# A change to a kernel

A Trainium2 kernel in raw Bass. Each change is traced through the code before it is run; then its result is given, and at the end why.

## The inputs

The reference program's inputs, by name, type and shape:

~~~text
x: float32 [32, 64, 256]
ctx_512: float32 [32, 64, 64]
L0_attn_conv_w: float32 [256, 1, 4]
L0_attn_conv_b: float32 [256]
L0_attn_x_proj_w: float32 [160, 256]
L0_attn_dt_proj_w: float32 [256, 128]
L0_attn_dt_proj_b: float32 [256]
L0_attn_A_log: float32 [256, 16]
L0_attn_D_param: float32 [256]
L0_xattn_Wq: float32 [2048, 256]
L0_xattn_w_kc_q: float32 [16, 128, 192]
L0_xattn_w_kc_kv: float32 [16, 128, 64]
L0_xattn_W_qr: float32 [16, 192, 64]
L0_xattn_W_kr: float32 [16, 64, 64]
L0_xattn_Wo: float32 [256, 2048]
L0_ffn_gate_w: float32 [8, 256]
L0_ffn_w1: float32 [8, 256, 176]
L0_ffn_w2: float32 [8, 176, 256]
L0_ffn_w3: float32 [8, 256, 176]
L0_ffn_sw1: float32 [256, 176]
L0_ffn_sw2: float32 [176, 256]
L0_ffn_sw3: float32 [256, 176]
~~~

## The kernel

This version passes the check below. Parts that the changes do not touch are left out, as marked.

~~~python
import numpy as np
import concourse.bass as bass
import concourse.mybir as mybir
from contextlib import ExitStack
P = 128
D = 256
KD = D // P
T_ALL, SEQ = 2048, 64
GT = 512
NG = T_ALL // GT
TT = GT // P
NB = GT // SEQ
NBP = NB // 2
NS, RANK, TAPS = 16, 128, 4
H, DC, DQ, R = 16, 64, 192, 64
HP = H // 2
QT = 2 * DQ // P
E, HID = 8, 176
MT = -(-((E + 1) * HID) // P)
RING = 3
LOG_FLOOR = 1e-38
EPS = 1e-5
UNITS = [0, 0, 0, 0, 0, 2, 2, 2] + [1, 1, 1, 0, 1, 1, 0, 1, 1, 0, 1, 1, 1]
TAIL_AT = (1, 5)
assert len(UNITS) == HP + MT and sum(UNITS) == NS
def states(step, ahead):
    first = sum(UNITS[:step])
    return range(first, first + UNITS[step]) if ahead else range(0)
LN_PARTS = (1, 1, 2)
def ln_var(k):
    return 2 * TT // LN_PARTS[k] + 2
def ln_out(k):
    return 3 * TT // LN_PARTS[k] + 6
CONV_N = KD * TAPS
SP_M, SP_DT, SP_N = 1, 12, 13
SMALL = 1 / 64
SPLIT_N = 4
UNIT_N = 4
TAIL_YT, TAIL_X1, TAIL_N = 2, 4, 4
KV_N = 5
PROD_N = 2 * QT
SM_MAX, SM_N = 1, 2
POOL_ADDS = (5, 10, 14)
DOWN_LAG = 6
GATE_N = 29
FFN_N = 2
def before(g, per, s, depth):
    return g * per + max(0, s + 1 - depth)
CREDIT = {"sync": {"out_done": 16},
          "tensor": dict.fromkeys(["pe_hu", "pe_ctx", "pe_sc", "pe_w2", "pe_qp", "pe_at", "pe_comb",
                                   "pe_qb"], 1),
          "scalar": dict.fromkeys(["act_g", "act_hq", "act_b", "act_c"], 1),
          "gpsimd": dict.fromkeys(["pool_at", "pool_act", "pool_hc", "kv"], 1),
          "vector": dict.fromkeys(["x2_ready", "ffn", "unit", "tail", "y_add"], 1)}
CREDIT_OF = {name: c for names in CREDIT.values() for name, c in names.items()}
class Sems(dict):
    def at(self, name, n):
        return self[name], n + CREDIT_OF.get(name, 0)
class Steps:
    def __init__(self, eng, s, name, per):
        self.eng, self.s, self.name, self.per, self.k, self.base = eng, s, name, per, 0, 0
    def start(self, round_):
        assert self.k in (0, self.per), (self.k, self.per)
        self.base, self.k = round_ * self.per, 0
        return self
    def mark(self, instruction):
        self.k += 1
        instruction.then_inc(self.s[self.name], 1)
    def at(self, k):
        return self.s.at(self.name, self.base + k)
    def link(self, instruction):
        self.mark(instruction)
        self.eng.wait_ge(*self.at(self.k))
def build(nc, a, out):
    f32, bf16 = mybir.dt.float32, mybir.dt.bfloat16
    ALU, ACT, AX = mybir.AluOpType, mybir.ActivationFunctionType, mybir.AxisListType
    ctx = ExitStack()
    with ctx:
        def sb(name, shape, dt=f32):
            return ctx.enter_context(nc.sbuf_tensor(name, shape, dt))
        def sem(name):
            return ctx.enter_context(nc.semaphore(name))
        ident = sb("ident", [P, P])
        sel_bc = sb("sel_bc", [96, 2 * NS, P], bf16)
        sel_comb = sb("sel_comb", [96, MT, P], bf16)
# ... lines 86 to 93 left out
        dtw = sb("dtw", [RANK, D])
        gate_w = sb("gate_w", [P, KD, E])
        prio = sb("prio", [P, E])
        minus_half = sb("minus_half", [P, TT])
        wf = sb("wf", [P, KD, H * DQ])
        n_mat = sb("n_mat", [P, HP, 2, 4, DC])
        u_mat = sb("u_mat", [P, HP, D])
        w2 = sb("w2", [P, MT, D])
        w13 = sb("w13", [P, RING, 2, KD, P])
        x_raw = sb("x_raw", [P, TT, D])
        x1 = sb("x1", [P, TT, D])
        x2 = sb("x2", [P, TT, D])
        ln_stats = [sb(f"ln_stats{k}", [P, TT, 6]) for k in range(3)]
        ln_mv = [sb(f"ln_mv{k}", [P, TT, 2]) for k in range(3)]
        ln_s = [sb(f"ln_s{k}", [P, 3, TT]) for k in range(3)]
        conv_in = sb("conv_in", [P, KD, NB, SEQ + TAPS - 1])
        xc = sb("xc", [P, KD, GT])
# ... lines 111 to 138 left out
        at = [0]
# ... lines 140 to 160 left out
        x3t = part(KD * GT).rearrange("p (k n) -> p k n", k=KD)
        th_f = part(2 * GT).rearrange("p (k n) -> p k n", k=2)
        xn3 = region[:, 0:TT * D].rearrange("p (t d) -> p t d", t=TT)
# ... lines 164 to 168 left out
        comb_t = sb("comb_t", [96, GT], bf16)
        bank = [ctx.enter_context(nc.psum_tensor(f"bank{i}", [P, GT], f32)) for i in range(8)]
        px, y_ps = bank[0], [bank[1], bank[2]]
        q_ps, r2, r3 = [bank[3], bank[4], bank[5]], bank[6], bank[7]
        hu_ps = [bank[3], bank[4], bank[5]]
        x3_ps = [bank[5], bank[6]]
# ... lines 175 to 186 left out
        LN_SEM = [("ln1", "pow1"), ("ln2", "pow2"), ("ln3", "pow3")]
        @block.sync
        def _(sp):
            for name, c in CREDIT["sync"].items():
                sp.sem_inc(s[name], c)
            def load(name, dst, src):
                sp.dma_start(dst, src).then_inc(s[name], 16)
            def load_x(g):
                sp.wait_ge(*s.at("tail", g * TAIL_N))
                load("ld_x", x_raw[:, :, :], a["x"][bass.ds(g * GT, GT), :].rearrange("(n p) d -> p n d", p=P))
            def load_ctx(g):
                sp.wait_ge(*s.at("kv", g * KV_N))
                src = a["ctx"][bass.ds(g * GT, GT), :].rearrange("(b l) d -> l b d", l=SEQ)
                for dup in range(2):
                    load("ld_c", kr[dup * SEQ:(dup + 1) * SEQ, :, :], src)
            def stream_w13(g):
                for m in range(MT):
                    sp.wait_ge(*s.at("pe_hu", before(g, MT, m, RING)))
                    load(f"ld_w13_{m % RING}", w13[:, m % RING], a["w13"][m])
            load_x(0)
# ... lines 207 to 229 left out
            def store(g):
                sp.wait_ge(*s.at("x2_ready", (g + 1) * 4))
                sp.dma_start(out[bass.ds(g * GT, GT), :].rearrange("(n p) d -> p n d", p=P),
                             x2[:, :, :]).then_inc(s["out_done"], 16)
# ... lines 234 to 242 left out
        def _(pool):
# ... lines 244 to 256 left out
            def rstd(k, g):
                dve_sem, pool_sem = LN_SEM[k]
                for part_ in range(LN_PARTS[k]):
                    ts = slice(part_ * TT // LN_PARTS[k], (part_ + 1) * TT // LN_PARTS[k])
                    pool.wait_ge(*s.at(dve_sem, (g * LN_PARTS[k] + part_) * ln_out(k) + ln_var(k)))
                    nc.gpsimd.tensor_tensor(ln_s[k][:, 1, ts], ln_s[k][:, 0, ts], minus_half[:, ts],
                                            ALU.pow).then_inc(s[pool_sem], 1)
# ... lines 264 to 278 left out
            def unit(g, n):
                pool.wait_ge(*s.at("unit", (g * NS + n) * UNIT_N + 4))
                pool.wait_ge(*s.at("act_c", g * NS + n + 1))
                if n:
                    pool.wait_ge(*s.at("y_add", g * (NS - 1) + n - 1))
                else:
                    pool.wait_ge(*s.at("tail", g * TAIL_N))
                c = c_sb[:, n % 2:n % 2 + 1, :].to_broadcast([P, KD, GT])
                nc.gpsimd.tensor_tensor(hc[:, :, :] if n else y[:, :, :], h[:, :, :], c,
                                        ALU.mult).then_inc(s["pool_hc"], 1)
                if n in POOL_ADDS:
                    pool.wait_ge(*s.at("pool_hc", g * NS + n + 1))
                    nc.gpsimd.tensor_tensor(y[:, :, :], y[:, :, :], hc[:, :, :], ALU.add).then_inc(s["y_add"], 1)
            def norm(g, p):
                n = g * HP + p
                pool.wait_ge(*s.at("softmax", n * SM_N + SM_N))
                pool.wait_ge(*s.at("pe_at", n))
                inv = sm_s[:, 2, :].unsqueeze(2).to_broadcast([P, NB, SEQ])
                nc.gpsimd.tensor_tensor(sh, ex, inv, ALU.mult).then_inc(s["pool_at"], 1)
            def ffn_tile(g, m):
                n = g * MT + m
                pool.wait_ge(*s.at("ffn", (n + 1) * FFN_N))
                pool.wait_ge(*s.at("act_g", n + 1))
                nc.gpsimd.tensor_tensor(act_h[:, m, :], th_f[:, m % 2, :], gw[:, m % 2, :],
                                        ALU.mult).then_inc(s["pool_act"], 1)
# ... lines 304 to 328 left out
        def _(act):
            for name, c in CREDIT["scalar"].items():
                act.sem_inc(s[name], c)
            def evict(dst, src, name):
                nc.scalar.activation(dst, src, ACT.Copy).then_inc(s[name], 1)
            act.wait_ge(*s.at("ld_mix", 7 * 16))
            nc.scalar.activation(a_neg[:, :, :], a_neg[:, :, :], ACT.Exp).then_inc(s["a_ready"], 1)
            def front_conv_in(g):
                act.wait_ge(*s.at("pe_x1t", g + 1))
                for k in range(KD):
                    evict(conv_in[:, k, :, TAPS - 1:], y_ps[k][:, :].rearrange("p (b t) -> p b t", b=NB),
                          "act_conv_in")
            def front_tanh(g):
                act.wait_ge(*s.at("conv", (g + 1) * CONV_N))
                nc.scalar.activation(th_c, acc[:, :, :], ACT.Tanh).then_inc(s["act_tanh"], 1)
            def front_proj(g):
                act.wait_ge(*s.at("pe_proj", 2 * g + 1))
                evict(dt_raw, px[:, :], "act_dt_raw")
                act.wait_ge(*s.at("pe_proj", 2 * g + 2))
                evict(bc_hi[:, :], y_ps[0][0:96, :], "act_bc_hi")
                evict(bc_parts[0:32, :], y_ps[0][0:32, :], "act_bc_part")
            def front_z(g):
                act.wait_ge(*s.at("pe_z", g + 1))
                for k in range(KD):
                    nc.scalar.activation(zs[:, k, :], y_ps[k][:, :], ACT.Identity,
                                         bias=dt_b[:, k:k + 1]).then_inc(s["act_z"], 1)
            def front_log(g):
                act.wait_ge(*s.at("softplus", g * SP_N + SP_M))
                nc.scalar.activation(sp_e[:, :, :], sp_e[:, :, :], ACT.Exp).then_inc(s["act_e"], 1)
                act.wait_ge(*s.at("act_e", g + 1))
                nc.scalar.activation(sp_ln[:, :, :], sp_e[:, :, :], ACT.Ln, bias=1.0).then_inc(s["act_ln"], 1)
            def decay(g, n):
                act.wait_ge(*s.at("unit", before(g, NS, n, 2) * UNIT_N))
                act.wait_ge(*s.at("softplus", g * SP_N + SP_DT))
                for k in range(KD):
                    dst = da[:, n % 2, k, :].rearrange("p (b t) -> p b t", b=NB)[:, :, 1:]
                    src = dt_[:, k, :].rearrange("p (b t) -> p b t", b=NB)[:, :, 1:]
                    nc.scalar.activation(dst, src, ACT.Exp, scale=a_neg[:, k, n:n + 1]).then_inc(s["act_da"], 1)
            def take_b(g, n):
                act.wait_ge(*s.at("pe_b", g * NS + n + 1))
                act.wait_ge(*s.at("unit", before(g, NS, n, 2) * UNIT_N))
                evict(b_sb[:, n % 2, :], y_ps[0][:, :], "act_b")
            def take_c(g, n):
                act.wait_ge(*s.at("pe_c", g * NS + n + 1))
                act.wait_ge(*s.at("pool_hc", before(g, NS, n, 2)))
                evict(c_sb[:, n % 2, :], px[:, :], "act_c")
            def fetch(g, n):
                take_b(g, n)
                decay(g, n)
                take_c(g, n)
            def tail_hq(g):
                act.wait_ge(*s.at("pe_x2t", g + 1))
                act.wait_ge(*s.at("pe_qb", g * HP * QT))
                for k in range(KD):
                    evict(hq[:, k, :], tail_ps[k][:, :], "act_hq")
            def keys(g):
                act.wait_ge(*s.at("pe_kv", g + 1))
                act.wait_ge(*s.at("pe_sc", g * HP))
                for k, b in enumerate((q_ps[1], r3)):
                    evict(kb[:, 4 * k:4 * k + 4, :], b[:, :].rearrange("p (b c) -> p b c", c=P), "act_kb")
            def pair_qp(g, p):
                n = g * HP + p
                act.wait_ge(*s.at("pe_qp", n + 1))
                act.wait_ge(*s.at("pe_sc", n))
                evict(qp, r2[:, :], "act_qp")
            def pair_at(g, p):
                n = g * HP + p
                act.wait_ge(*s.at("pe_at", n + 1))
                act.wait_ge(*s.at("pe_ctx", n))
                evict(at_t, r3[:, :].rearrange("p (b s) -> p b s", b=NBP), "act_at")
            def pair_exp(g, p):
                n = g * HP + p
# ... lines 401 to 406 left out
            def pair_ctx(g, p):
                n = g * HP + p
                act.wait_ge(*s.at("pe_ctx", n + 1))
                if p == 0:
                    act.wait_ge(*s.at("pe_w2", g))
                evict(ctx_t[:, p, :], r3[:, :], "act_ctx")
            def ffn_tile(g, m):
                n = g * MT + m
                act.wait_ge(*s.at("pe_hu", n + 1))
                act.wait_ge(*s.at("pool_act", before(g, MT, m, 2)))
                nc.scalar.activation(th_f[:, m % 2, :], hu_ps[2 * m % 3][:, :], ACT.Tanh,
                                     scale=0.5).then_inc(s["act_tf"], 1)
            def ffn_gate(g, m):
                n = g * MT + m
                act.wait_ge(*s.at("pe_g", n + 1))
                act.wait_ge(*s.at("pool_act", before(g, MT, m, 2)))
                evict(gw[:, m % 2, :], r3[:, :], "act_g")
            act.wait_ge(*s.at("a_ready", 1))
            nc.scalar.mul(a_neg[:, :, :], a_neg[:, :, :], -1.0).then_inc(s["a_ready"], 1)
            act.wait_ge(*s.at("a_ready", 2))
            front_conv_in(0)
            front_tanh(0)
            front_proj(0)
            front_z(0)
            front_log(0)
            def fold_query(hd):
                act.wait_ge(*s.at("pe_prep1", hd + 1))
                for k in range(KD):
                    evict(wf[:, k, hd * DQ:(hd + 1) * DQ], bank[3 + hd % 2][:, k * DQ:(k + 1) * DQ], "prep1_out")
            def fold_pair(p):
                act.wait_ge(*s.at("pe_prep2", p + 1))
                for c in range(2):
                    src = bank[3 + 2 * c + p % 2][:, 0:4 * DC].rearrange("p (b d) -> p b d", b=4)
                    evict(n_mat[:, p, c, 0:4:3, :], src[:, 0:4:3, :], "prep2_out")
                    for b, rows in ((1, slice(0, SEQ)), (2, slice(SEQ, P))):
                        evict(n_mat[rows, p, c, b, :], src[rows, b, :], "prep2_out")
                act.wait_ge(*s.at("pe_prep3", p + 1))
                evict(u_mat[:, p, :], bank[7][:, 0:D], "prep3_out")
            act.wait_ge(*s.at("mem_set", 8))
            fetch(0, 0)
            for n in range(NS):
                if n < NS // 4:
                    for hd in range(4 * n, 4 * n + 4):
                        fold_query(hd)
                if n >= NS // 2:
                    fold_pair(n - NS // 2)
                if n + 1 < NS:
                    fetch(0, n + 1)
            tail_hq(0)
            keys(0)
            def body(g, ahead):
                for p in range(HP):
                    now = states(p, ahead)
                    pair_qp(g, p)
                    if ahead and p == 1:
                        front_tanh(g + 1)
                    if ahead and p == 2:
                        front_proj(g + 1)
                    if ahead and p == 3:
                        front_z(g + 1)
                    for n in now[:1]:
                        take_b(g + 1, n)
                    if p:
                        pair_at(g, p - 1)
                    for n in now[:1]:
                        take_c(g + 1, n)
                    pair_exp(g, p)
                    if ahead and p == 0:
                        front_conv_in(g + 1)
                    for n in now[:1]:
                        decay(g + 1, n)
                    for n in now[1:]:
                        take_b(g + 1, n)
                    if p:
                        pair_ctx(g, p - 1)
                    for n in now[1:]:
                        take_c(g + 1, n)
                        decay(g + 1, n)
                    if ahead and p == 3:
                        front_log(g + 1)
                pair_at(g, HP - 1)
                pair_ctx(g, HP - 1)
                act.wait_ge(*s.at("pe_x3t", 2 * g + 2))
                for k in range(KD):
                    evict(x3t[:, k, :], x3_ps[k][:, :], "act_x3t")
                act.wait_ge(*s.at("pe_logit", g + 1))
                nc.scalar.activation(gt[0][:, :, :], r3[:, 0:TT * E].rearrange("p (t e) -> p t e", e=E),
                                     ACT.Exp, scale=-1.0).then_inc(s["act_ge"], 1)
                for m in range(MT):
                    now = states(HP + m, ahead)
                    for n in now:
                        take_b(g + 1, n)
                    ffn_tile(g, m)
                    if m == 1:
                        act.wait_ge(*s.at("pe_comb", g + 1))
                        evict(comb_t[:, :], r3[0:96, :], "act_comb")
                    if m:
                        ffn_gate(g, m - 1)
                    for n in now:
                        take_c(g + 1, n)
                        decay(g + 1, n)
                ffn_gate(g, MT - 1)
                if ahead:
                    tail_hq(g + 1)
                    keys(g + 1)
            with act.Fori(0, NG - 1) as i:
                body(i, True)
            body(NG - 1, False)
        @block.vector
        def _(dve):
            for name, c in CREDIT["vector"].items():
                dve.sem_inc(s[name], c)
            V = nc.vector
            dve.wait_ge(*s.at("ld_mix", 7 * 16))
            V.tensor_scalar(conv_w[:, :, :], conv_w[:, :, :], 0.5, None, ALU.mult).then_inc(s["conv_scaled"], 1)
            V.tensor_scalar(conv_b, conv_b, 0.5, None, ALU.mult).then_inc(s["conv_scaled"], 1)
            dve.wait_ge(*s.at("conv_scaled", 2))
            dve.wait_ge(*s.at("mem_set", 8))
            ln = [Steps(dve, s, LN_SEM[k][0], ln_out(k)) for k in range(3)]
            def layernorm(k, g, x, xn, part_=0):
                st, mv, w = ln_stats[k], ln_mv[k], ln_s[k]
                n = g * LN_PARTS[k] + part_
                tiles = range(part_ * TT // LN_PARTS[k], (part_ + 1) * TT // LN_PARTS[k])
                ts = slice(tiles[0], tiles[-1] + 1)
                step = ln[k].start(n)
                for t in tiles:
                    step.mark(V.bn_stats(st[:, t, :], x[:, t, :]))
                dve.wait_ge(*step.at(len(tiles)))
                step.mark(V.memset(w[:, 2, ts], 0.0))
                for t in tiles:
                    step.mark(V.bn_aggr(mv[:, t, :], st[:, t, :]))
                dve.wait_ge(*step.at(2 * len(tiles) + 1))
                step.mark(V.tensor_scalar(w[:, 0, ts], mv[:, ts, 1], EPS, None, ALU.add))
                dve.wait_ge(*s.at(LN_SEM[k][1], n + 1))
                step.link(V.tensor_tensor(w[:, 2, ts], w[:, 1, ts], w[:, 1, ts], ALU.mult))
                step.link(V.tensor_tensor(w[:, 2, ts], w[:, 2, ts], w[:, 0, ts], ALU.mult))
                step.link(V.tensor_scalar(w[:, 2, ts], w[:, 2, ts], -0.5, 1.5, ALU.mult, ALU.add))
                step.link(V.tensor_tensor(w[:, 1, ts], w[:, 2, ts], w[:, 1, ts], ALU.mult))
                for t in tiles:
                    step.mark(V.tensor_scalar(xn[:, t, :], x[:, t, :], mv[:, t, 0:1], w[:, 1, t:t + 1],
                                              ALU.subtract, ALU.mult))
            def front_ln(g):
                dve.wait_ge(*s.at("ld_x", (g + 1) * 16))
                layernorm(0, g, x_raw, xn1)
# ... lines 551 to 565 left out
            def front_silu(g):
                dve.wait_ge(*s.at("act_tanh", g + 1))
                V.scalar_tensor_tensor(out=xc[:, :, :], in0=th_c, scalar=1.0, in1=acc[:, :, :],
                                       op0=ALU.add, op1=ALU.mult).then_inc(s["xc_ready"], 1)
# ... lines 570 to 579 left out
            def front_abs(g):
                soft.start(g)
                dve.wait_ge(*s.at("act_z", (g + 1) * KD))
                soft.mark(V.scalar_tensor_tensor(out=sp_e[:, :, :], in0=zs, scalar=-1.0, in1=zs,
                                                 op0=ALU.mult, op1=ALU.min))
# ... lines 585 to 607 left out
            def add_y(g, n):
                if n and n not in POOL_ADDS:
                    dve.wait_ge(*s.at("pool_hc", g * NS + n + 1))
                    dve.wait_ge(*s.at("y_add", g * (NS - 1) + n - 1))
                    V.tensor_tensor(y[:, :, :], y[:, :, :], hc[:, :, :], ALU.add).then_inc(s["y_add"], 1)
            def unit(g, n):
                steps.start(g * NS + n)
                dve.wait_ge(*s.at("act_b", g * NS + n + 1))
                b = b_sb[:, n % 2:n % 2 + 1, :].to_broadcast([P, KD, GT])
                steps.mark(V.tensor_tensor(v[:, :, :], u[:, :, :], b, ALU.mult))
                dve.wait_ge(*s.at("act_da", (g * NS + n + 1) * KD))
                d3 = da[:, n % 2].rearrange("p k (b t) -> p (k b) t", b=NB)[:, :, 1:]
                steps.mark(V.tensor_scalar(d3, d3, LOG_FLOOR, None, ALU.max))
                dve.wait_ge(*steps.at(1))
                steps.mark(V.tensor_scalar(v[:, :, :], v[:, :, :], LOG_FLOOR, None, ALU.max))
                if n:
                    add_y(g, n - 1)
                dve.wait_ge(*steps.at(3))
                dve.wait_ge(*s.at("pool_hc", before(g, NS, n, 1)))
                steps.link(V.tensor_tensor_scan(h[:, :, :].rearrange("p k t -> p (k t)"),
                                                da[:, n % 2].rearrange("p k t -> p (k t)"),
                                                v[:, :, :].rearrange("p k t -> p (k t)"),
                                                0.0, ALU.mult, ALU.add))
# ... lines 631 to 663 left out
            def softmax_inv(g, p):
                n = g * HP + p
                dve.wait_ge(*s.at("act_ex", (n + 1) * NB))
                dve.wait_ge(*s.at("pool_at", n))
                sm.mark(V.reciprocal(sm_s[:, 2, :], sm_s[:, 1, :]))
            gate = Steps(dve, s, "gate", GATE_N)
            def route(g):
                gate.start(g)
                tiny = lambda k: g_s[:, k, :]
                wide = lambda k: g_s[:, k, :].unsqueeze(2).to_broadcast([P, TT, E])
                pr = prio[:, :].unsqueeze(1).to_broadcast([P, TT, E])
                step, tt = gate.link, V.tensor_tensor
                dve.wait_ge(*s.at("act_ge", g + 1))
                step(V.tensor_scalar(gt[1][:, :, :], gt[0][:, :, :], 1.0, None, ALU.add))
                step(V.reciprocal(gt[2][:, :, :], gt[1][:, :, :]))
                left = gt[2]
                for k, hot in ((0, gt[3]), (1, gt[4])):
                    step(V.tensor_reduce(tiny(k), left[:, :, :], axis=AX.X, op=ALU.max))
                    step(tt(hot[:, :, :], left[:, :, :], wide(k), ALU.is_equal))
                    step(tt(hot[:, :, :], hot[:, :, :], pr, ALU.mult))
                    step(V.tensor_reduce(tiny(2), hot[:, :, :], axis=AX.X, op=ALU.max))
                    step(tt(hot[:, :, :], hot[:, :, :], wide(2), ALU.is_equal))
                    if k == 0:
                        step(V.scalar_tensor_tensor(out=gt[5][:, :, :], in0=hot[:, :, :], scalar=-2.0,
                                                    in1=left[:, :, :], op0=ALU.mult, op1=ALU.add))
                        left = gt[5]
                step(tt(tiny(3), tiny(0), tiny(1), ALU.add))
                step(V.tensor_scalar(tiny(3), tiny(3), 1e-20, None, ALU.add))
                step(V.reciprocal(tiny(4), tiny(3)))
                for k in range(2):
                    step(tt(tiny(5 + k), tiny(k), tiny(4), ALU.mult))
                    step(V.tensor_scalar(tiny(5 + k), tiny(5 + k), 1.25, None, ALU.mult))
                    step(tt(gt[3 + k][:, :, :], gt[3 + k][:, :, :], wide(5 + k), ALU.mult))
                step(tt(gt[6][:, :, :], gt[3][:, :, :], gt[4][:, :, :], ALU.add))
                step(V.tensor_copy(g_bf[:, 0], gt[6][:, :, :]))
                step(tt(gt[1][:, :, :], gt[6][:, :, :], g_bf[:, 0], ALU.subtract))
                dve.wait_ge(*s.at("pe_comb", g))
                gate_hi = V.tensor_copy(comb[:, :, 0:E], g_bf[:, 0])
                gate.mark(gate_hi)
                gate.link(V.tensor_copy(g_bf[:, 1], gt[1][:, :, :]))
                return tt
            def route_parts(g):
                gate.mark(V.tensor_copy(comb[:, :, 32:32 + E], g_bf[:, 1]))
                gate.mark(V.tensor_tensor(comb[:, :, 64:64 + E], gt[1][:, :, :], g_bf[:, 1], ALU.subtract))
            f = Steps(dve, s, "ffn", FFN_N)
            def ffn_tile(g, m):
                f.start(g * MT + m)
                dve.wait_ge(*s.at("act_tf", g * MT + m + 1))
                hb, ub = hu_ps[2 * m % 3], hu_ps[(2 * m + 1) % 3]
                th = th_f[:, m % 2, :]
                f.link(V.scalar_tensor_tensor(out=th, in0=th, scalar=1.0, in1=hb[:, :], op0=ALU.add, op1=ALU.mult))
                f.mark(V.tensor_tensor(th, th, ub[:, :], ALU.mult))
# ... lines 716 to 725 left out
            def body(g, ahead):
# ... lines 727 to 729 left out
                for p in range(HP):
                    softmax_max(g, p)
                    if p + 1 < HP:
                        products(g, p + 1)
                    if ahead and p == 1:
                        front_silu(g + 1)
                    if ahead and p == 2:
                        front_split(g + 1)
                    if ahead and p == 3:
                        front_abs(g + 1)
                    if ahead and p == 4:
                        front_log1p(g + 1)
                    softmax_inv(g, p)
                    if ahead and p == 0:
                        front_conv(g + 1)
                    if ahead and p == 4:
                        front_dt(g + 1)
                    for n in states(p, ahead):
                        unit(g + 1, n)
                dve.wait_ge(*s.at("out_done", g * 16))
                for j in range(2):
                    dve.wait_ge(*s.at("pe_wo", 2 * g + j + 1))
                    V.tensor_tensor(x2[:, 2 * j:2 * j + 2, :], x1[:, 2 * j:2 * j + 2, :],
                                    q_ps[j][:, :].rearrange("p (t d) -> p t d", t=2),
                                    ALU.add).then_inc(s["x2_ready"], 1)
                    dve.wait_ge(*s.at("x2_ready", g * 4 + j + 1))
                    layernorm(2, g, x2, xn3, j)
                route(g)
                route_parts(g)
                for m in range(MT):
                    ffn_tile(g, m)
                    for n in states(HP + m, ahead):
                        unit(g + 1, n)
                if ahead:
                    tail(g + 1)
                dve.wait_ge(*s.at("pe_w2", g + 1))
                for j, b in enumerate(w2_ps):
                    V.tensor_tensor(x2[:, 2 * j:2 * j + 2, :], x2[:, 2 * j:2 * j + 2, :],
                                    b[:, :].rearrange("p (t d) -> p t d", t=2), ALU.add).then_inc(s["x2_ready"], 1)
            with dve.Fori(0, NG - 1) as i:
                body(i, True)
            body(NG - 1, False)
        @block.tensor
        def _(pe):
            for name, c in CREDIT["tensor"].items():
                pe.sem_inc(s[name], c)
            mm = nc.tensor.matmul
            def group(b, pairs, name=None):
                for i_, (l, r) in enumerate(pairs):
                    last = mm(b, l, r, start=i_ == 0, stop=i_ == len(pairs) - 1)
                if name:
                    last.then_inc(s[name], 1)
            def to_channels(xn, banks, name, tiles=range(TT)):
                for k in range(KD):
                    for t in tiles:
                        last = nc.tensor.transpose(banks[k][:, t * P:(t + 1) * P], xn[:, t, k * P:(k + 1) * P],
                                                   ident[:, :])
                last.then_inc(s[name], 1)
            def front_x1t(g):
                pe.wait_ge(*s.at("ln1", (g + 1) * ln_out(0)))
                pe.wait_ge(*s.at("act_hq", g * KD))
                to_channels(xn1, y_ps, "pe_x1t")
            def front_proj(g):
                pe.wait_ge(*s.at("xc_ready", g + 1))
                pe.wait_ge(*s.at("act_conv_in", (g + 1) * KD))
                pe.wait_ge(*s.at("act_c", g * NS))
                group(px[:, :], [(xp_dt[:, k, :], xc[:, k, :]) for k in range(KD)], "pe_proj")
                group(y_ps[0][0:96, :], [(xp_bc[:, k, :], xc[:, k, :]) for k in range(KD)], "pe_proj")
            def front_z(g):
                pe.wait_ge(*s.at("act_dt_raw", g + 1))
                pe.wait_ge(*s.at("act_bc_part", g + 1))
                pe.wait_ge(*s.at("bc_split", g * SPLIT_N + 1))
                for k in range(KD):
                    group(y_ps[k][:, :], [(dtw[:, k * P:(k + 1) * P], dt_raw)], "pe_z" if k == KD - 1 else None)
            def send_b(g, n):
                if n == 0:
                    pe.wait_ge(*s.at("bc_split", (g + 1) * SPLIT_N))
                    pe.wait_ge(*s.at("act_z", (g + 1) * KD))
                pe.wait_ge(*s.at("act_b", g * NS + n))
                group(y_ps[0][:, :], [(sel_bc[:, n, :], bc_parts[:, :])], "pe_b")
            def send_c(g, n):
                if n == 0:
                    pe.wait_ge(*s.at("act_dt_raw", g + 1))
                pe.wait_ge(*s.at("act_c", g * NS + n))
                group(px[:, :], [(sel_bc[:, NS + n, :], bc_parts[:, :])], "pe_c")
            def tail_yt(g):
                pe.wait_ge(*s.at("tail", g * TAIL_N + TAIL_YT))
                for t in range(TT):
                    for k in range(KD):
                        at_ = (t % 2) * D + k * P
                        last = nc.tensor.transpose(tail_ps[t // 2][:, at_:at_ + P], yt[:, k, t * P:(t + 1) * P],
                                                   ident[:, :])
                last.then_inc(s["pe_yt"], 1)
            def tail_x2t(g):
                pe.wait_ge(*s.at("ln2", (g + 1) * ln_out(1)))
                to_channels(xn2, tail_ps, "pe_x2t")
            def keys(g):
                pe.wait_ge(*s.at("kv", (g + 1) * KV_N))
                pe.wait_ge(*s.at("ffn", g * MT * FFN_N))
                pe.wait_ge(*s.at("act_g", g * MT))
                for b in range(NB):
                    last = nc.tensor.transpose((q_ps[1], r3)[b // 4][:, (b % 4) * P:(b % 4 + 1) * P], bd[:, b, :],
                                               ident[:, :])
                last.then_inc(s["pe_kv"], 1)
            def query(g, p):
                n = g * HP + p
                if p == 0:
                    pe.wait_ge(*s.at("act_hq", (g + 1) * KD))
                for t in range(QT):
                    if p == 0 and t == 1:
                        pe.wait_ge(*s.at("act_kb", 2 * g + 1))
                    if p:
                        pe.wait_ge(*s.at("prod_done", (n - 1) * PROD_N + 2 * t + 2))
                    c = (p * QT + t) * P
                    group(q_ps[t][:, :], [(wf[:, k, c:c + P], hq[:, k, :]) for k in range(KD)], "pe_qb")
            def latent_query(g, p):
                n = g * HP + p
                pe.wait_ge(*s.at("prod_done", (n + 1) * PROD_N))
                if p:
                    pe.wait_ge(*s.at("act_ex", n * NB))
                else:
                    pe.wait_ge(*s.at("x2_ready", g * 4))
                todo = [(t, c) for t in range(2) for c in range(2)]
                for i_, (t, c) in enumerate(todo):
                    for hd in range(2):
                        blk, tile = (t, t) if hd == 0 else (2 + t, 1 + t)
                        last = mm(r2[hd * DC:(hd + 1) * DC, :], n_mat[:, p, c, blk, :], prod[:, tile, c, :],
                                  start=i_ == 0, stop=i_ == len(todo) - 1)
                last.then_inc(s["pe_qp"], 1)
            def scores(g, p):
                n = g * HP + p
# ... lines 861 to 863 left out
                for bp in range(NBP):
                    for o in range(2):
                        b = 2 * bp + o
                        last = mm(r2[o * SEQ:(o + 1) * SEQ, bp * P:(bp + 1) * P], qp[:, b * SEQ:(b + 1) * SEQ],
                                  kb[:, b, :], start=bp == 0, stop=bp == NBP - 1, skip_group_check=True)
                last.then_inc(s["pe_sc"], 1)
            def weights_t(g, p):
                n = g * HP + p
                pe.wait_ge(*s.at("pool_at", n + 1))
                if p:
                    pe.wait_ge(*s.at("act_ctx", n))
                w = sh.rearrange("p (b h) l -> p b (h l)", b=NBP)
                for bp in range(NBP):
                    last = nc.tensor.transpose(r3[:, bp * P:(bp + 1) * P], w[:, bp, :], ident[:, :])
                last.then_inc(s["pe_at"], 1)
            def context(g, p):
                n = g * HP + p
                pe.wait_ge(*s.at("act_at", n + 1))
                for b in range(NB):
                    last = mm(r3[:, b * SEQ:(b + 1) * SEQ], bd[:, b, :],
                              at_t[:, b // 2, (b % 2) * SEQ:(b % 2 + 1) * SEQ],
                              start=b == 0, stop=b == NB - 1, skip_group_check=True)
                last.then_inc(s["pe_ctx"], 1)
            def project(g, p, j):
                pe.wait_ge(*s.at("act_ctx", g * HP + p + 1))
                if p == 0:
                    pe.wait_ge(*s.at("prod_done", (g + 1) * HP * PROD_N))
                for t in (2 * j, 2 * j + 1):
                    last = mm(q_ps[j][:, (t % 2) * D:(t % 2 + 1) * D], ctx_t[:, p, t * P:(t + 1) * P],
                              u_mat[:, p, :], start=p == 0 and t % 2 == 0, stop=p == HP - 1,
                              skip_group_check=True)
                if p == HP - 1:
                    last.then_inc(s["pe_wo"], 1)
            def ffn_up(g, m, w):
                slot = m % RING
                pe.wait_ge(*s.at(f"ld_w13_{slot}", (g * len(range(slot, MT, RING)) + m // RING + 1) * 16))
                if m == 0:
                    pe.wait_ge(*s.at("act_x3t", (g + 1) * KD))
                j = 2 * m + w
                if j >= 3:
                    last_m, last_w = divmod(j - 3, 2)
                    pe.wait_ge(*s.at("ffn", (g * MT + last_m) * FFN_N + last_w + 1))
                group(hu_ps[j % 3][:, :], [(w13[:, m % RING, w, k, :], x3t[:, k, :]) for k in range(KD)],
                      "pe_hu" if w else None)
            def ffn_gate(g, m):
                n = g * MT + m
                if m:
                    pe.wait_ge(*s.at("act_g", n))
                else:
                    pe.wait_ge(*s.at("act_comb", g + 1))
                group(r3[:, :], [(sel_comb[:, m, :], comb_t[:, :])], "pe_g")
            def ffn_down(g, m, ahead):
                n = g * MT + m
                pe.wait_ge(*s.at("pool_act", n + 1))
                if m == 0:
                    pe.wait_ge(*s.at("act_x3t", (g + 1) * KD))
                    if ahead:
                        pe.wait_ge(*s.at("act_z", (g + 2) * KD))
                for t in range(TT):
                    last = mm(w2_ps[t // 2][:, (t % 2) * D:(t % 2 + 1) * D], act_h[:, m, t * P:(t + 1) * P],
                              w2[:, m, :], start=m == 0 and t % 2 == 0, stop=m == MT - 1, skip_group_check=True)
                if m == MT - 1:
                    last.then_inc(s["pe_w2"], 1)
            pe.wait_ge(*s.at("ld_const", 96))
            pe.wait_ge(*s.at("ld_mix", 7 * 16))
            front_x1t(0)
            front_proj(0)
            front_z(0)
            def fold_query(hd):
                if hd >= 2:
                    pe.wait_ge(*s.at("prep1_out", (hd - 1) * KD))
                for k in range(KD):
                    last = mm(bank[3 + hd % 2][:, k * DQ:(k + 1) * DQ], wq_in[:, hd, k * P:(k + 1) * P],
                              wkq_in[:, hd, :], start=k == 0, stop=k == KD - 1, skip_group_check=True)
                last.then_inc(s["pe_prep1"], 1)
            def fold_pair(p):
                pe.wait_ge(*s.at("prep1_out", H * KD))
                if p >= 2:
                    pe.wait_ge(*s.at("prep2_out", (p - 1) * 6))
                for c in range(2):
                    rows = slice(c * R, (c + 1) * R)
                    wqr = wqr_in[rows, 2 * p:2 * p + 2, :].rearrange("p h q -> p (h q)")
                    for blk, (tile, hd) in enumerate(((0, 0), (1, 0), (1, 1), (2, 1))):
                        last = mm(bank[3 + 2 * c + p % 2][:, blk * DC:(blk + 1) * DC],
                                  wqr[:, tile * P:(tile + 1) * P], wkr_in[rows, 2 * p + hd, :],
                                  start=blk == 0, stop=blk == 3, skip_group_check=True)
                last.then_inc(s["pe_prep2"], 1)
                if p >= 1:
                    pe.wait_ge(*s.at("prep3_out", p))
                for hd in range(2):
                    last = mm(bank[7][hd * DC:(hd + 1) * DC, 0:D], wkv_in[:, 2 * p + hd, :],
                              wo_in[:, 2 * p + hd, :], start=True, stop=True)
                last.then_inc(s["pe_prep3"], 1)
            send_b(0, 0)
            send_c(0, 0)
            pe.wait_ge(*s.at("ld_prep1", 32))
            for n in range(NS):
                if n < NS // 4:
                    for hd in range(4 * n, 4 * n + 4):
                        fold_query(hd)
                if n == NS // 2:
                    pe.wait_ge(*s.at("ld_prep2", 5 * 16))
                if n >= NS // 2:
                    fold_pair(n - NS // 2)
                if n + 1 < NS:
                    send_b(0, n + 1)
                    send_c(0, n + 1)
            tail_yt(0)
            tail_x2t(0)
            pe.wait_ge(*s.at("prep2_out", HP * 6))
            pe.wait_ge(*s.at("prep3_out", HP))
            pe.wait_ge(*s.at("ld_w2", 16))
            keys(0)
            def body(g, ahead):
                query(g, 0)
                for p in range(HP):
                    now = states(p, ahead)
                    latent_query(g, p)
                    for n in now[:1]:
                        send_b(g + 1, n)
                    if p:
                        weights_t(g, p - 1)
                    scores(g, p)
                    for n in now[:1]:
                        send_c(g + 1, n)
                    if ahead and p == 0:
                        front_x1t(g + 1)
                    if p + 1 < HP:
                        query(g, p + 1)
                    if ahead and p == 1:
                        front_proj(g + 1)
                    if ahead and p == 2:
                        front_z(g + 1)
                    for n in now[1:]:
                        send_b(g + 1, n)
                    if p:
                        context(g, p - 1)
                    for n in now[1:]:
                        send_c(g + 1, n)
                for p in range(HP - 1):
                    project(g, p, 0)
                weights_t(g, HP - 1)
                context(g, HP - 1)
                project(g, HP - 1, 0)
                for p in range(HP):
                    project(g, p, 1)
                for j in range(2):
                    pe.wait_ge(*s.at("ln3", (g * 2 + j + 1) * ln_out(2)))
                    to_channels(xn3, x3_ps, "pe_x3t", (2 * j, 2 * j + 1))
                pe.wait_ge(*s.at("act_x3t", (g + 1) * KD))
                for t in range(TT):
                    for k in range(KD):
                        last = mm(r3[:, t * E:(t + 1) * E], x3t[:, k, t * P:(t + 1) * P], gate_w[:, k, :],
                                  start=(t, k) == (0, 0), stop=(t, k) == (TT - 1, KD - 1), skip_group_check=True)
                last.then_inc(s["pe_logit"], 1)
                for m in range(MT):
                    now = states(HP + m, ahead)
                    ffn_up(g, m, 0)
                    for n in now:
                        send_b(g + 1, n)
                    ffn_up(g, m, 1)
                    if m == 1:
                        pe.wait_ge(*s.at("gate", (g + 1) * GATE_N))
                        for t in range(TT):
                            last = nc.tensor.transpose(r3[0:96, t * P:(t + 1) * P], comb[:, t, :], ident[:, :])
                        last.then_inc(s["pe_comb"], 1)
                    if m:
                        ffn_gate(g, m - 1)
                    for n in now:
                        send_c(g + 1, n)
                    if m >= DOWN_LAG:
                        ffn_down(g, m - DOWN_LAG, ahead)
                ffn_gate(g, MT - 1)
                for m in range(MT - DOWN_LAG, MT):
                    if ahead and m == MT - DOWN_LAG + TAIL_AT[0]:
                        tail_yt(g + 1)
                    if ahead and m == MT - DOWN_LAG + TAIL_AT[1]:
                        tail_x2t(g + 1)
                    ffn_down(g, m, ahead)
                if ahead:
                    keys(g + 1)
            with pe.Fori(0, NG - 1) as i:
                body(i, True)
            body(NG - 1, False)
def rope_table(length, dim):
    inv = (1.0 / 10000.0 ** (np.arange(0, dim, 2, dtype=np.float32) / dim)).astype(np.float32)
    f = np.arange(length, dtype=np.float32)[:, None] * inv[None, :]
    return np.repeat(np.sin(f), 2, axis=-1), np.repeat(np.cos(f), 2, axis=-1)
def constants():
    sin_q, cos_q = rope_table(SEQ, DQ)
    sin_k, cos_k = rope_table(SEQ, DC)
    j = np.arange(QT * P) % DQ
    half = DQ // 2
    sin_t = (sin_q[:, (j + half) % DQ] * np.where(j < half, 1.0, -1.0)).T
    rope_q = np.stack([cos_q[:, j].T, sin_t]).reshape(2, QT, P, SEQ).transpose(2, 0, 1, 3)
    sign = np.where(np.arange(DC) < DC // 2, -1.0, 1.0)
    rope_k = np.tile(np.stack([cos_k, sin_k * sign], axis=1), (2, 1, 1))
# ... lines 1061 to 1068 left out
    return {"ident": np.eye(P, dtype=f32), "rope_q": rope_q.astype(f32), "rope_k": rope_k.astype(f32),
            "sel_bc": sel_bc.astype(np.dtype("bfloat16")),
            "sel_comb": sel_comb.reshape(96, MT, P).astype(np.dtype("bfloat16")),
            "prio": np.tile(np.arange(E, 0, -1, dtype=f32), (P, 1))}
def laid_out(x, ctx_512, L0_attn_conv_w, L0_attn_conv_b, L0_attn_x_proj_w, L0_attn_dt_proj_w, L0_attn_dt_proj_b,
# ... lines 1074 to 1077 left out
    def halves(w):
        return n(w).reshape(KD, P, -1).transpose(1, 0, 2)
# ... lines 1080 to 1082 left out
    def packed(w, sw):
        cols = np.concatenate([n(w).transpose(1, 0, 2).reshape(D, E * HID), n(sw),
                               np.zeros((D, pad), np.float32)], axis=1)
        return cols.reshape(KD, P, MT, P).transpose(2, 1, 0, 3)
    w2 = np.concatenate([n(L0_ffn_w2).reshape(E * HID, D), n(L0_ffn_sw2), np.zeros((pad, D), np.float32)])
    qr = n(L0_xattn_W_qr).transpose(2, 0, 1)
    return {
# ... lines 1090 to 1098 left out
        "wqr": np.concatenate([qr, np.roll(qr, -(DQ // 2), axis=2)]),
        "gate_w": halves(n(L0_ffn_gate_w).T), "w2": w2.reshape(MT, P, D).transpose(1, 0, 2),
        "w13": np.stack([packed(L0_ffn_w1, L0_ffn_sw1), packed(L0_ffn_w3, L0_ffn_sw3)], axis=2),
    }
def kernel(**inputs):
# ... lines 1104 to 1107 left out
    aps = {k[3:]: nc.dram_tensor(k, v.shape, mybir.dt.from_np(v.dtype), kind="ExternalInput").ap()
           for k, v in arrays.items()}
    out = nc.dram_tensor("out", (T_ALL, D), mybir.dt.float32, kind="ExternalOutput").ap()
# ... lines 1111 to 1114 left out
~~~

## The check

Each version is built for the chip and then run in the instruction-level simulator with its race detector on. The run must end, and the outputs must be finite and agree with the reference within bounds. A version can fail by a data race, a semaphore race, a deadlock, NaN or inf, wrong values, a read of memory that it has not written, or a refusal by the build. The simulator fills memory that was never written with NaN and refuses most reads of bytes that still belong to an earlier tile. The race detector takes semaphore waits and drains, with what follows from them, as order. Queue order serves between TensorE's matmuls and transposes, except in the row-tile case below; on another engine it does not order a compute instruction's write after an earlier compute instruction's read, whatever the distance. It also counts as data races, when nothing orders them, two engines on one PSUM bank and 32-partition quadrant, reads included; two matmuls from different row tiles of one tiling mode into one bank and quadrant; and two Pool instructions in which different Q7 cores both read or both write the same 16 partitions, the cores being counted from each operand's start partition. A wait on an engine's compute instruction covers its earlier compute instructions. Most reads of SBUF or PSUM bytes last written under another tensor's name are refused, padding included.

## Change 1, to the kernel above

~~~diff
--- before.py
+++ after.py
@@ -22,6 +22,7 @@
 EPS = 1e-5
 UNITS = [0, 0, 0, 0, 0, 2, 2, 2] + [1, 1, 1, 0, 1, 1, 0, 1, 1, 0, 1, 1, 1]
 TAIL_AT = (1, 5)
+X3_EARLY = 3
 assert len(UNITS) == HP + MT and sum(UNITS) == NS
 def states(step, ahead):
     first = sum(UNITS[:step])
@@ -462,8 +463,6 @@
                         front_tanh(g + 1)
                     if ahead and p == 2:
                         front_proj(g + 1)
-                    if ahead and p == 3:
-                        front_z(g + 1)
                     for n in now[:1]:
                         take_b(g + 1, n)
                     if p:
@@ -482,13 +481,16 @@
                     for n in now[1:]:
                         take_c(g + 1, n)
                         decay(g + 1, n)
+                    if ahead and p == 2:
+                        front_z(g + 1)
                     if ahead and p == 3:
                         front_log(g + 1)
                 pair_at(g, HP - 1)
                 pair_ctx(g, HP - 1)
-                act.wait_ge(*s.at("pe_x3t", 2 * g + 2))
-                for k in range(KD):
-                    evict(x3t[:, k, :], x3_ps[k][:, :], "act_x3t")
+                for j in range(2):
+                    act.wait_ge(*s.at("pe_x3t", 2 * g + j + 1))
+                    evict(x3t[:, :, j * GT // 2:(j + 1) * GT // 2],
+                          x3_ps[j][:, :].rearrange("p (k n) -> p k n", k=KD), "act_x3t")
                 act.wait_ge(*s.at("pe_logit", g + 1))
                 nc.scalar.activation(gt[0][:, :, :], r3[:, 0:TT * E].rearrange("p (t e) -> p t e", e=E),
                                      ACT.Exp, scale=-1.0).then_inc(s["act_ge"], 1)
@@ -496,11 +498,12 @@
                     now = states(HP + m, ahead)
                     for n in now:
                         take_b(g + 1, n)
-                    ffn_tile(g, m)
-                    if m == 1:
+                    if m == 2:
                         act.wait_ge(*s.at("pe_comb", g + 1))
                         evict(comb_t[:, :], r3[0:96, :], "act_comb")
-                    if m:
+                        ffn_gate(g, 0)
+                    ffn_tile(g, m)
+                    if m >= 2:
                         ffn_gate(g, m - 1)
                     for n in now:
                         take_c(g + 1, n)
@@ -754,10 +757,11 @@
                                     ALU.add).then_inc(s["x2_ready"], 1)
                     dve.wait_ge(*s.at("x2_ready", g * 4 + j + 1))
                     layernorm(2, g, x2, xn3, j)
-                route(g)
-                route_parts(g)
                 for m in range(MT):
                     ffn_tile(g, m)
+                    if m == 0:
+                        route(g)
+                        route_parts(g)
                     for n in states(HP + m, ahead):
                         unit(g + 1, n)
                 if ahead:
@@ -894,17 +898,42 @@
                               skip_group_check=True)
                 if p == HP - 1:
                     last.then_inc(s["pe_wo"], 1)
+            def half_up(g, m, w, j):
+                slot, use = m % RING, 2 * m + w
+                pe.wait_ge(*s.at(f"ld_w13_{slot}", (g * len(range(slot, MT, RING)) + m // RING + 1) * 16))
+                pe.wait_ge(*s.at("act_x3t", 2 * g + j + 1))
+                if use < 2:
+                    pe.wait_ge(*s.at("x2_ready", g * 4 + use + 1))
+                for k in range(KD):
+                    cols = slice(j * GT // 2, (j + 1) * GT // 2)
+                    last = mm(hu_ps[use % 3][:, cols], w13[:, slot, w, k, :], x3t[:, k, cols],
+                              start=(j, k) == (0, 0), stop=(j, k) == (1, KD - 1), skip_group_check=True)
+                if w and j:
+                    last.then_inc(s["pe_hu"], 1)
             def ffn_up(g, m, w):
-                slot = m % RING
+                slot, use = m % RING, 2 * m + w
                 pe.wait_ge(*s.at(f"ld_w13_{slot}", (g * len(range(slot, MT, RING)) + m // RING + 1) * 16))
-                if m == 0:
-                    pe.wait_ge(*s.at("act_x3t", (g + 1) * KD))
-                j = 2 * m + w
-                if j >= 3:
-                    last_m, last_w = divmod(j - 3, 2)
-                    pe.wait_ge(*s.at("ffn", (g * MT + last_m) * FFN_N + last_w + 1))
-                group(hu_ps[j % 3][:, :], [(w13[:, m % RING, w, k, :], x3t[:, k, :]) for k in range(KD)],
+                last_m, last_w = divmod(use - 3, 2)
+                pe.wait_ge(*s.at("ffn", (g * MT + last_m) * FFN_N + last_w + 1))
+                group(hu_ps[use % 3][:, :], [(w13[:, slot, w, k, :], x3t[:, k, :]) for k in range(KD)],
                       "pe_hu" if w else None)
+            def x3_rows(g, j):
+                pe.wait_ge(*s.at("ln3", (g * 2 + j + 1) * ln_out(2)))
+                for k in range(KD):
+                    for t in range(2):
+                        at_ = (2 * k + t) * P
+                        last = nc.tensor.transpose(x3_ps[j][:, at_:at_ + P], xn3[:, 2 * j + t, k * P:(k + 1) * P],
+                                                   ident[:, :])
+                last.then_inc(s["pe_x3t"], 1)
+            def logits(g, j):
+                pe.wait_ge(*s.at("act_x3t", 2 * g + j + 1))
+                pe.wait_ge(*s.at("act_ctx", (g + 1) * HP))
+                for t in (2 * j, 2 * j + 1):
+                    for k in range(KD):
+                        last = mm(r3[:, t * E:(t + 1) * E], x3t[:, k, t * P:(t + 1) * P], gate_w[:, k, :],
+                                  start=(t, k) == (0, 0), stop=(t, k) == (TT - 1, KD - 1), skip_group_check=True)
+                if j:
+                    last.then_inc(s["pe_logit"], 1)
             def ffn_gate(g, m):
                 n = g * MT + m
                 if m:
@@ -916,7 +945,7 @@
                 n = g * MT + m
                 pe.wait_ge(*s.at("pool_act", n + 1))
                 if m == 0:
-                    pe.wait_ge(*s.at("act_x3t", (g + 1) * KD))
+                    pe.wait_ge(*s.at("act_x3t", 2 * g + 2))
                     if ahead:
                         pe.wait_ge(*s.at("act_z", (g + 2) * KD))
                 for t in range(TT):
@@ -979,6 +1008,8 @@
                 for p in range(HP):
                     now = states(p, ahead)
                     latent_query(g, p)
+                    if ahead and p == 2:
+                        front_proj(g + 1)
                     for n in now[:1]:
                         send_b(g + 1, n)
                     if p:
@@ -990,14 +1021,12 @@
                         front_x1t(g + 1)
                     if p + 1 < HP:
                         query(g, p + 1)
-                    if ahead and p == 1:
-                        front_proj(g + 1)
-                    if ahead and p == 2:
-                        front_z(g + 1)
                     for n in now[1:]:
                         send_b(g + 1, n)
                     if p:
                         context(g, p - 1)
+                    if ahead and p == 2:
+                        front_z(g + 1)
                     for n in now[1:]:
                         send_c(g + 1, n)
                 for p in range(HP - 1):
@@ -1006,28 +1035,32 @@
                 context(g, HP - 1)
                 project(g, HP - 1, 0)
                 for p in range(HP):
+                    if p == HP - X3_EARLY:
+                        x3_rows(g, 0)
                     project(g, p, 1)
-                for j in range(2):
-                    pe.wait_ge(*s.at("ln3", (g * 2 + j + 1) * ln_out(2)))
-                    to_channels(xn3, x3_ps, "pe_x3t", (2 * j, 2 * j + 1))
-                pe.wait_ge(*s.at("act_x3t", (g + 1) * KD))
-                for t in range(TT):
-                    for k in range(KD):
-                        last = mm(r3[:, t * E:(t + 1) * E], x3t[:, k, t * P:(t + 1) * P], gate_w[:, k, :],
-                                  start=(t, k) == (0, 0), stop=(t, k) == (TT - 1, KD - 1), skip_group_check=True)
-                last.then_inc(s["pe_logit"], 1)
+                logits(g, 0)
+                first = ((0, 0), (0, 1), (1, 0))
+                for m, w in first:
+                    half_up(g, m, w, 0)
+                x3_rows(g, 1)
+                logits(g, 1)
+                for m, w in first:
+                    half_up(g, m, w, 1)
                 for m in range(MT):
                     now = states(HP + m, ahead)
-                    ffn_up(g, m, 0)
-                    for n in now:
-                        send_b(g + 1, n)
-                    ffn_up(g, m, 1)
-                    if m == 1:
+                    if m == 2:
                         pe.wait_ge(*s.at("gate", (g + 1) * GATE_N))
                         for t in range(TT):
                             last = nc.tensor.transpose(r3[0:96, t * P:(t + 1) * P], comb[:, t, :], ident[:, :])
                         last.then_inc(s["pe_comb"], 1)
+                        ffn_gate(g, 0)
+                    if m >= 2:
+                        ffn_up(g, m, 0)
+                    for n in now:
+                        send_b(g + 1, n)
                     if m:
+                        ffn_up(g, m, 1)
+                    if m >= 2:
                         ffn_gate(g, m - 1)
                     for n in now:
                         send_c(g + 1, n)
~~~

### Trace

1. Hunks in order.
- New constant `X3_EARLY = 3`.
- ACT `body`: `front_z` moves from early p=3 to the end of p=2 (y_ps, zs, `act_z`).
- ACT: the x3t eviction becomes one per half j, reading x3_ps[j] with a `(k n)` layout; `act_x3t` still gains 2 per g.
- ACT FFN loop: the comb eviction moves from m=1 to m=2, ahead of `ffn_tile`, and is followed by `ffn_gate(g, 0)`. The later `ffn_gate(m-1)` runs for m>=2.
- DVE: `route` and `route_parts` move behind `ffn_tile(g, 0)`.
- PE: new `half_up`, `x3_rows`, `logits`; `ffn_up` loses its m==0 wait. `ffn_down` has its count respelled.
- PE: `front_proj` moves to p=2 after `latent_query`; `front_z` moves to p=2 after `context`.
- PE tail: `x3_rows(g, 0)` sits inside the second project loop, then logits and halves follow. In the FFN loop, comb and `ffn_gate(g, 0)` go to m==2, ahead of `send_b`.

2. Front moves. Does PE `front_proj(g+1)` at p=2 still meet its partners? It waits on `xc_ready` g+2, which DVE raises at p=1, and ACT consumes `pe_proj` at p=2 after `pair_qp`. PE `front_z` needs `bc_split` from DVE's p=2 `front_split`. The DVE work ahead of that is `products(g, 3)`, fed by `query(g, 3)`, which PE issues before `front_z`. ACT takes `pe_z` last in p=2. No cycle appears in the printed lines; `front_split`, `products` and `softmax_max` are left out.

3. x3 rows, half 0. x3_ps[0] is bank 5, which is also hu_ps[2] and q_ps[2]. The reads of q_ps[2] are behind `prod_done` `(g + 1) * HP * PROD_N` in `project` p=0. Of `pe_wo`, `ln3` part 0 needs only 2g+1, raised by `project(g, HP-1, 0)` before the second project loop, so the early transpose can proceed. Columns (2k+t)*128 give k=0 at 0..255 and k=1 at 256..511, matching `"p (k n) -> p k n", k=KD` with n=256. Shapes agree.

4. Does writing x3t half 0 early hit xn3 part 1? xn3 is `region[:, 0:TT*D]`, while x3t comes from `part`, whose offsets are left out. The printed lines do not settle that overlap.

5. PSUM accumulation in `half_up`. Use 0 goes to bank 3, use 1 to bank 4, use 2 to bank 5. The flag `start` is set only at (j,k)=(0,0). The Trainium skill's PSUM page says such a matmul clears the whole bank's written bits. Columns 256..511 at j=1, k=0 are therefore overwritten, and k=1 adds. Between the halves PE writes only bank 6 (`x3_rows(g, 1)`) and bank 7 (`logits`), so no second start hits banks 3 to 5. `logits` follows the same pattern in bank 7, with nothing in between on that bank.

6. Bank ownership in `half_up`. DVE reads q_ps[0] and q_ps[1] for x2; `x2_ready` g*4+1 and g*4+2 guard uses 0 and 1. Bank 5 is evicted by ACT before `act_x3t` 2g+1. Bank 7's last context read is closed by `act_ctx` `(g + 1) * HP`. Bank 6 carried scores, whose consumers precede the last `act_ctx` through the `pool_at`, `pe_at` chain, apart from the left-out `pair_exp` and `softmax_max`.

7. `pe_hu` count: `half_up(0, 1, j=1)` gives one for m=0; `ffn_up(m, 1)` for m=1..12 gives twelve; 13 per g, as before. `ffn_up(1, 1)` is use 3, divmod(0,2)=(0,0), waiting for DVE's read of bank 3. `ffn_up(2, 0)` is use 4, (0,1). `ffn_up` is never called with use below 3, so removing the guard is harmless.

8. FFN loop, first trip g=0 with ahead true, m=0. UNITS has eight leading entries summing to 6, then 1,1,1,0. States at steps 8, 9, 10 are therefore n=6, n=7, n=8. PE: `send_b(1, 6)`, `send_c(1, 6)`. ACT: `take_b(1, 6)`, `ffn_tile(0)`, `take_c`, `decay`. DVE: `ffn_tile(0)` gets `act_tf`, then `route` waits on `act_ge`, which ACT issued before the loop. This step pairs up in the printed lines.

9. m=1. PE: `send_b(1, 7)`, `ffn_up(1, 1)` after DVE's first ffn link, `send_c(1, 7)`. ACT: `take_b(1, 7)`, `ffn_tile(1)`, `take_c(1, 7)`, `decay`. The visible order agrees on both sides; Pool's body order is left out.

10. m=2 is the changed pairing: does `take_b` on ACT agree with the moved comb block on PE? PE now runs, in order:
- `pe.wait_ge(*s.at("gate", (g + 1) * GATE_N))`, four transposes, `pe_comb`;
- `ffn_gate(g, 0)`, which for m=0 does `pe.wait_ge(*s.at("act_comb", g + 1))`, that is 1;
- `ffn_up(g, 2, 0)`;
- only then `send_b(1, 8)`, the increment of `pe_b` to 16+9=25.

ACT at m=2 runs first `for n in now: take_b(g + 1, n)` with n=8. Its opening line is `act.wait_ge(*s.at("pe_b", g * NS + n + 1))`, with the argument g being 1, hence 25. Only after it comes `evict(comb_t[:, :], r3[0:96, :], "act_comb")`.

11. Could either count be met another way? `pe_b` is raised only by `send_b`: 16 for g=0 in the prologue, then n=0..5 in steps 5 to 7, 6 and 7 at m=0 and m=1, making 24. Neither `pe_b` nor `act_comb` is in CREDIT, so no head start exists. `act_comb` has a single incrementing line, after the blocked wait. Each engine's waits hold its own later instructions, so PE stands on `act_comb` 1 and ACT on `pe_b` 25. In the old order `send_b` came between the two `ffn_up` calls, and comb was transposed at m=1 after it; `ffn_gate(g, 0)` followed `send_b`, so the cycle is new.

12. Does this depend on timing? No. If either engine stalls earlier, the run hangs all the same; if both reach m=2 of g=0, the circle closes on every schedule. The g=3 body has `ahead` false and empty states, but the run does not get there.

13. Remaining places. `ffn_down(g, 0)` waits on `act_x3t` 2g+2, equal in value to the old count. The new matmul and activation operands keep SBUF inputs for PE, PSUM outputs within one bank, and an fp32 PSUM read for ACT. Nothing illegal shows.

14. Weighing: the uncertain x3t/xn3 overlap rests on left-out offsets. The circle at m=2 between `act_comb` and `pe_b` is fixed by printed lines and met in the first loop trip. Forecast: the kernel would stop with PE and ACT waiting on each other.

Verdict before the run: it deadlocks (chance of passing: 3 in 100).

### Result

The version deadlocked.

~~~text
DeadlockException: Deadlock detected!
simulate(): machine quiescent with 8 timeline(s) still parked — deadlock:
  Core 0: ACT waits for PE, PE waits for ACT.
  The program has branches, so an instruction said to be still to come may never run.
  Core 0: ACT is stuck at I-5851 (FusedRegOps, just before kernel.py:334): pe_b (Sem135) is 24 and must be >= 25. PE I-4403 (Matmult, kernel.py:783) adds 1 on each pass of its loop, and PE is stuck in that loop at I-4740; 15 more instructions would add to it.
  Core 0: PE is stuck at I-4740 (Matmult, kernel.py:783): act_comb (Sem170) is 0 and must be >= 1. ACT I-1553 (Activation, kernel.py:334) would add 1, but comes 2 instructions after I-5851, where ACT is stuck; 1 more instruction would add to it.
  Core 0: DVE is stuck at I-3122 (RegisterAlu, just before kernel.py:615): pool_hc (Sem141) is 23 and must be >= 24. PL I-391 (TensorTensor, kernel.py:288) adds 1 on each pass of its loop, and PL is stuck in that loop at I-504; 15 more instructions would add to it.
  Core 0: SP is stuck at I-120 (DMACopy, kernel.py:194): pe_hu (Sem171) is 3 and must be >= 4. PE I-4705 (Matmult, kernel.py:909) adds 1 on each pass of its loop, and PE is stuck in that loop at I-4740; 25 more instructions would add to it.
  Core 0: PL is stuck at I-504 (TensorTensor, kernel.py:303): act_g (Sem175) is 1 and must be >= 2. ACT I-1556 (Activation, kernel.py:334) would add 1, but comes 4 instructions after I-5851, where ACT is stuck; 25 
~~~

## Trying a fix

Steps 10 and 11 found it: ACT's `pe_b` 24 against 25 is `take_b(1, 8)`, and PE's `act_comb` 0 against 1 is `ffn_gate(0, 0)`. DVE, SP and Pool wait downstream. Moving ACT's `take_b` behind the comb block matches PE's new order; the message's tail is cut.

~~~diff
--- before.py
+++ after.py
@@ -497,10 +497,10 @@
                 for m in range(MT):
                     now = states(HP + m, ahead)
-                    for n in now:
-                        take_b(g + 1, n)
                     if m == 2:
                         act.wait_ge(*s.at("pe_comb", g + 1))
                         evict(comb_t[:, :], r3[0:96, :], "act_comb")
                         ffn_gate(g, 0)
+                    for n in now:
+                        take_b(g + 1, n)
                     ffn_tile(g, m)
                     if m >= 2:
~~~

ACT now raises `act_comb` and then `act_g`, which frees PE to reach `send_b(1, 8)` and Pool to run its tile 0. Pool's unit 6 then likely frees DVE. No count, bank or buffer changes, and `take_b` keeps both its waits. The remaining risk is a race hidden so far, above all early `x3t` writes against left-out `region` offsets; the closed circle outweighs it. Chance of passing: 80 in 100.

The patched version passed the check.

The pass bears out the forecast: with PE's new order matched, the run ends, with no race reported. It cures the circular wait. The order given up is `take_b` for state 8 ahead of the comb eviction. Moving PE's `send_b` ahead of its comb block would break the same circle, untested. The remark on Pool's unit 6 guessed at left-out lines, marked likely. The patched version was not run on a chip.

## Why change 1 failed

The deciding rule is that each engine's wait holds its own later instructions, so two engines that each wait for a count which the other raises only after its own wait can never go on when neither count has the credit it needs. A chip would hang too: the engines run separate in-order streams joined only by semaphores. In the passing kernel, PE issued both `send_b` and, at m=1, the comb transposes before `ffn_gate(g, 0)`.

The trace in hindsight. The forecast of a deadlock was right, and steps 10 and 11 decided it.

Steps 2, 6 and 9 leaned on left-out lines, and step 4 left the x3t and xn3 overlap open on the unseen `part` offsets. The patched version keeps that early x3t write and passed, which settles the overlap for the checker only.

To carry over. When a block with a wait moves past another handshake in an engine's loop, write the waits and increments of the engines concerned for that trip side by side and check that no waits form a circle, each needing an increment that stands behind another of them.
